# A change to a kernel

A Trainium2 kernel in raw Bass. Each change is traced through the code before it is run; then its result is given, and at the end why.

## The inputs

From the reference program:

~~~python
kernel_name = 'mk_seq_preln_d1_jaxref_r8_5f08cf'
~~~

The reference program's inputs, by name, type and shape:

~~~text
L0_attn_x: float32 [4, 1024, 128]
L0_attn_W_in: float32 [8, 16, 64]
L0_attn_conv_w: float32 [8, 32, 4]
L0_attn_conv_b: float32 [8, 32]
L0_attn_W_xp: float32 [8, 32, 33]
L0_attn_W_dt: float32 [8, 1, 32]
L0_attn_b_dt: float32 [8, 32]
L0_attn_A_log: float32 [8, 32, 16]
L0_attn_Dp: float32 [8, 32]
L0_attn_W_out: float32 [8, 32, 16]
L0_ffn_Wr: float32 [128, 8]
L0_ffn_br: float32 [8]
L0_ffn_W1: float32 [8, 128, 256]
L0_ffn_b1: float32 [8, 256]
L0_ffn_W2: float32 [8, 256, 128]
L0_ffn_b2: float32 [8, 128]
~~~

## The kernel

This version passes the check below. Parts that the changes do not touch are left out, as marked.

~~~python
from contextlib import ExitStack
import concourse.bass as bass
from concourse import mybir
F32 = mybir.dt.float32
BF16 = mybir.dt.bfloat16
ALU = mybir.AluOpType
ACT = mybir.ActivationFunctionType
AX_X = mybir.AxisListType.X
P = 128
H = 8
DH = P // H
NT, NS, NQ = 2, 4, 4
DI = NT * NS * NQ
DT = NS * NQ
N = 16
E = 8
HID = 256
TOK = 512
SEQ = 1024
TT = TOK // P
TAPS = 4
# ... lines 22 to 30 stand in the diff
K_ORD = K_HM2 + H
K_END = K_ORD + TT * E
C_CW, C_CB = 0, NT * TAPS
C_XP = C_CB + NT
C_BDT = C_XP + NT * XP
# ... lines 36 to 41 stand in the diff
    n_chunks = x.shape[0] // TOK
    n_pairs = n_chunks // 2
    ctx = ExitStack()
    with ctx:
        def sb(name, shape, dt=F32):
            return ctx.enter_context(nc.sbuf_tensor(name, shape, dt))
        def sem(name):
            return ctx.enter_context(nc.semaphore(name))
# ... lines 50 to 58 left out
        w1 = sb("w1", [P, E, HID])
        b1 = sb("b1", [P, E * 2])
        w2 = sb("w2", [P, E, 2, P])
        b2 = sb("b2", [E, P])
# ... lines 63 to 68 left out
        minus_half = sb("minus_half", [P, TT])
# ... lines 70 to 78 left out
        xc = sb("xc", [P, 2, NT, TOK])
# ... lines 80 to 82 left out
        val = sb("val", [P, 2, NT, TOK])
        pieces = sb("pieces", [P, 3, 2, NT, TOK], BF16)
# ... lines 85 to 90 left out
        yg = sb("yg", [P, NT, TOK])
        xres = sb("xres", [P, TT, P])
        x2 = sb("x2", [P, TT, P])
        st6c = sb("st6c", [P, TT, 6])
        mvc = sb("mvc", [P, TT, 2])
        varc = sb("varc", [P, TT])
        rstdc = sb("rstdc", [P, TT])
        xn2 = sb("xn2", [P, TT, P])
        xn2T = sb("xn2T", [P, TOK])
        lg = sb("lg", [P, TT, E])
# ... lines 101 to 106 left out
        shifted = sb("shifted", [P, TT, E])
        expo = sb("expo", [P, TT, E])
        masked = sb("masked", [P, TT, E])
        total = sb("total", [P, TT])
        inv = sb("inv", [P, TT])
        gates = sb("gates", [P, TT, E])
        gT = sb("gT", [E, TOK])
        hid = sb("hid", [P, 2, 2, TOK])
        acc = sb("acc", [P, TT, P])
        ps_dt = [ctx.enter_context(nc.psum_tensor(f"ps_dt{i}", [P, TOK], F32)) for i in range(2)]
        ps_dx = [ctx.enter_context(nc.psum_tensor(f"ps_dx{i}", [P, TOK], F32)) for i in range(2)]
        ps_y = ctx.enter_context(nc.psum_tensor("ps_y", [P, TOK], F32))
        ps_a = ctx.enter_context(nc.psum_tensor("ps_a", [P, TOK], F32))
        ps_c = [ctx.enter_context(nc.psum_tensor(f"ps_c{i}", [P, TOK], F32)) for i in range(2)]
        ident = cst[:, K_ID:K_ID + P]
# ... lines 122 to 124 left out
        order = cst[:, K_ORD:K_ORD + TT * E].rearrange("p (t e) -> p t e", t=TT)
# ... lines 126 to 143 left out
        s_bc = sem("bc_ready")
        s_spa = sem("softplus_act")
        s_dt = sem("dt_ready")
        s_dx = sem("dtx_ready")
        s_pc = sem("pieces_act")
        s_re = sem("pieces_pool")
        s_sk = sem("stack_loaded")
# ... lines 151 to 163 left out
        s_st2 = sem("c_stats")
        s_rs2 = sem("c_rstd")
        s_xn2 = sem("c_normalized")
        s_t2 = sem("xn2_transposed")
        s_x2T = sem("xn2T_ready")
        s_lo = sem("router_full")
        s_rt = sem("routing_steps")
        s_ex = sem("router_exp")
# ... lines 172 to 178 stand in the diff
        s_ad = sem("expert_added")
        s_ao = sem("acc_parts")
        s_out = sem("out_stored")
        R_STEPS = 18
# ... lines 183 to 188 stand in the diff
            step(1, 0, None, 1)
            with eng.Fori(0, n_pairs - 1) as k:
                step(2 * k + 2, 2 * k + 1, 2 * k, 0)
                step(2 * k + 3, 2 * k + 2, 2 * k + 1, 1)
            step(None, n_chunks - 1, n_chunks - 2, 0)
            step(None, None, n_chunks - 1, 1)
        def nonneg(eng, s, value):
            if isinstance(value, int) and value <= 0:
                return
            eng.wait_ge(s, value)
        @block.sync
        def _(sp):
            sp.dma_start(cst[:, :], consts).then_inc(s_w1, 16)
            sp.dma_start(chn[:, :], chan).then_inc(s_w1, 16)
            sp.dma_start(win_c[:, :], w_in).then_inc(s_w1, 16)
            sp.dma_start(wdt_b[:, :], w_dt.partition_broadcast(P)).then_inc(s_w1, 16)
            sp.dma_start(alog[:, :], a_log).then_inc(s_w1, 16)
            sp.dma_start(w1[:, :, :], w_1.rearrange("e d h -> d e h")).then_inc(s_w2, 16)
            sp.dma_start(w2[:, :, :, :], w_2.rearrange("e (k h) d -> h e k d", h=P)).then_inc(s_w2, 16)
            sp.dma_start(wr[:, :], w_r).then_inc(s_w2, 16)
            sp.dma_start(br[:, :], b_r).then_inc(s_w2, 16)
            sp.dma_start(b1[:, :], b_1).then_inc(s_w2, 16)
            sp.dma_start(b2[:, :], b_2).then_inc(s_w2, 16)
            def load(dst, c, done):
                rows = x[bass.ds(c * TOK, TOK), :].rearrange("(t p) c -> p t c", p=P)
                sp.dma_start(dst[:, :, :], rows).then_inc(done, 16)
            def step(ca, cb, cc, par):
                if ca is not None:
# ... lines 217 to 225 stand in the diff
                if cc is not None:
                    sp.wait_ge(s_ad, 1 + E * (cc + 1))
                    rows = out[bass.ds(cc * TOK, TOK), :].rearrange("(t p) c -> p t c", p=P)
                    sp.dma_start(rows, acc[:, :, :]).then_inc(s_out, 16)
                    sp.wait_ge(s_out, 16 * (cc + 1))
                    if not (isinstance(cc, int) and cc == n_chunks - 1):
                        load(xres, cc + 1, s_xr)
# ... lines 233 to 236 left out
        def _(pool):
            def product(c, i, par):
                n = DI * c + i
                pool.wait_ge(s_h, n + 1)
                if i % NS == 0:
                    nonneg(pool, s_y, NR * c + i // NS - 1)
                if i == 0:
                    pool.wait_ge(s_bc, 2 * c + 2)
                pool.tensor_tensor(prod[:, n_mod(i), :], state[:, n_mod(i), :], bc[:, par, 1, :],
                                   ALU.mult).then_inc(s_pr, 1)
# ... lines 247 to 253 stand in the diff
                            g = i // NS
# ... lines 255 to 290 stand in the diff
                pool.tensor_tensor(yg[:, T, :], yg[:, T, :], sz[:, par, T, :], ALU.mult).then_inc(s_yg, 1)
            pool.wait_ge(s_sel, 1)
            steps(pool, step)
        @block.scalar
        def _(act):
            act.wait_ge(s_w1, 16 * SMALL)
            act.preload_act_table_set("natural_log_exp_and_others")
            act.activation(pos_a[:, :], alog[:, :], ACT.Exp).then_inc(s_apos, 1)
            def decays(c, i):
                n = DI * c + i
                T, q, s = channel(i)
                d = DT * T + NQ * s + q
                act.wait_ge(s_bdt, n + 1)
                nonneg(act, s_h, n - RING + 1)
                act.activation(decay[:, n_mod(i), :], ps_dt[i % 2][:, :], ACT.Exp,
                               scale=neg_a[:, d:d + 1]).then_inc(s_de, 1)
            def a_copy(dst, job, c, done):
                act.wait_ge(s_ta, 9 * c + job + 1)
                act.activation(dst, ps_a[:, :], ACT.Copy).then_inc(done, 1)
# ... lines 310 to 316 stand in the diff
                nonneg(act, s_dt, 2 * c + T)
                act.activation(soft[:, :], val[:, 0, T, :], ACT.Abs).then_inc(s_spa, 1)
                act.wait_ge(s_spa, 8 * c + 4 * T + 2)
                act.activation(soft[:, :], soft[:, :], ACT.Exp, scale=-1.0).then_inc(s_spa, 1)
                act.wait_ge(s_spa, 8 * c + 4 * T + 3)
                act.activation(soft[:, :], soft[:, :], ACT.Ln, bias=1.0).then_inc(s_spa, 1)
            def relu(c, e, half):
# ... lines 324 to 330 stand in the diff
                    nonneg(act, s_xn, TT * ca)
# ... lines 332 to 352 stand in the diff
                                    nonneg(act, s_yg, 2 * (ca - 1))
                                act.activation(sz[:, par, T, :], ps_a[:, :], ACT.Silu).then_inc(s_sz, 1)
# ... lines 355 to 398 stand in the diff
        def _(pe):
            pe.wait_ge(s_w1, 16 * SMALL)
            pe.wait_ge(s_sel, 1)
            pe.wait_ge(s_wmix, 1)
            def bcast(c, i, w, par):
                n = DI * c + i
                T, q, s = channel(i)
                if w == 0:
                    nonneg(pe, s_de, n - 1)
                    bank, done = ps_dt[i % 2], s_bdt
                else:
                    nonneg(pe, s_dr, n - 1)
                    bank, done = ps_dx[i % 2], s_bdx
                pe.matmul(bank[:, :], sel[:, q, :], stack[:, par, s, w, T, :],
                          start=True, stop=True).then_inc(done, 1)
            def y_group(c, g):
                q = g % NQ
                pe.wait_ge(s_pr, DI * c + NS * g + NS)
                if q == 0:
                    nonneg(pe, s_ys, 2 * c + g // NQ)
                for s in range(NS):
                    mm = pe.matmul(ps_y[32 * s:32 * s + 32, :], ysel[:, q, :], prod[:, n_mod(NS * g + s), :],
                                   start=(q == 0), stop=(q == NQ - 1))
                mm.then_inc(s_y, 1)
            def project(weights, rhs):
                for j, (a, b) in enumerate(zip(weights, rhs)):
# ... lines 425 to 548 stand in the diff
                        stage_c(cc, i)
            win2 = win[:, :, :].rearrange("p (m e) h -> p m (e h)", m=4)
            wbc2 = wbc[:, :, :, :, :].rearrange("p b t h n -> p b t (h n)")
            wdt2 = wdt[:, :, :, :, :].rearrange("p k t d h -> p k t (d h)")
            wout2 = wout[:, :, :, :].rearrange("p t h i -> p t (h i)")
            steps(pe, step)
        @block.vector
        def _(dve):
            dve.wait_ge(s_w1, 16 * SMALL)
            dve.memset(ones[:, :], 1.0)
            dve.memset(minus_half[:, :], -0.5)
# ... lines 560 to 563 left out
            for T in range(NT):
# ... lines 565 to 568 left out
                for T2 in range(NT):
                    dve.scalar_tensor_tensor(
# ... lines 571 to 573 left out
                        op0=ALU.mult, op1=ALU.mult)
                last = dve.tensor_tensor(
                    wout[:, T, :, :],
                    chn[:, C_WO + T * DH:C_WO + (T + 1) * DH].unsqueeze(1).to_broadcast([P, H, DH]),
                    head_of_ch.unsqueeze(2).to_broadcast([P, H, DH]), ALU.mult)
            last.then_inc(s_wmix, 1)
            dve.wait_ge(s_apos, 1)
# ... lines 581 to 586 stand in the diff
                nonneg(dve, s_h, n - 3)
                dve.tensor_tensor(drive[:, i % 4, :], ps_dx[i % 2][:, :], bc[:, par, 0, :],
                                  ALU.mult).then_inc(s_dr, 1)
            def scan(c, i, par):
                n = DI * c + i
# ... lines 592 to 602 left out
                dve.tensor_tensor_scan(state[:, n_mod(i), :], decay[:, n_mod(i), :], drive[:, i % 4, :],
                                       initial, ALU.mult, ALU.add).then_inc(s_h, 1)
            def carries(c, i):
                return half(c, NR) + i // NS + 1
            def half(c, per):
# ... lines 608 to 610 left out
            def stats(src, st, m, v, done, c, k):
# ... lines 612 to 617 left out
                if k == 2:
                    dve.wait_ge(done, 9 * c + 2 * TT)
                    dve.tensor_scalar(v[:, :], m[:, :, 1], EPS, None, ALU.add).then_inc(done, 1)
            def normalize(src, m, r, dst, done):
                for t in range(TT):
                    dve.tensor_scalar(dst[:, t, :], src[:, t, :], m[:, t, 0:1], r[:, t:t + 1],
                                      ALU.subtract, ALU.mult).then_inc(done, 1)
            def conv(c, k):
                for T in range(NT):
                    taps = chn[:, C_CW + TAPS * T + k:C_CW + TAPS * T + k + 1]
                    src = xin[:, T, k:k + TOK]
                    if k == 0:
                        dve.wait_ge(s_xin, 2 * c + T + 1)
                        if T == 0:
                            nonneg(dve, s_xc, 2 * c)
                        dve.tensor_scalar(cv[:, T, :], src, taps, chn[:, C_CB + T:C_CB + T + 1],
                                          ALU.mult, ALU.add).then_inc(s_cv, 1)
                    else:
                        dve.wait_ge(s_cv, 8 * c + 2 * k + T - 1)
                        dve.scalar_tensor_tensor(out=cv[:, T, :], in0=src, scalar=taps, in1=cv[:, T, :],
                                                 op0=ALU.mult, op1=ALU.add).then_inc(s_cv, 1)
            def softplus(c, T):
                dve.wait_ge(s_spa, 8 * c + 4 * T + 4)
                dve.scalar_tensor_tensor(out=val[:, 0, T, :], in0=val[:, 0, T, :], scalar=0.0, in1=soft[:, :],
                                         op0=ALU.max, op1=ALU.add).then_inc(s_dt, 1)
            def skip(c, T, par):
# ... lines 644 to 646 left out
                dve.scalar_tensor_tensor(out=yg[:, T, :], in0=xc[:, par, T, :],
                                         scalar=chn[:, C_DP + T:C_DP + T + 1], in1=ps_y[:, :],
                                         op0=ALU.mult, op1=ALU.add).then_inc(s_ys, 1)
            def over_e(ap):
                return ap.unsqueeze(2).to_broadcast([P, TT, E])
            def routing(c, k):
                base = R_STEPS * c
                if k > 0:
                    dve.wait_ge(s_rt, base + k)
                if k == 0:
                    dve.wait_ge(s_lo, c + 1)
                    op = dve.tensor_copy(lg[:, :, :], ps_c[0][:, 0:TT * E].rearrange("p (t e) -> p t e", t=TT))
                elif k == 1:
                    op = dve.tensor_reduce(top[:, 0, :], lg[:, :, :], AX_X, ALU.max)
                elif k == 2:
                    op = dve.tensor_tensor(eq[:, 0, :, :], lg[:, :, :], over_e(top[:, 0, :]), ALU.is_equal)
                elif k == 3:
                    op = dve.tensor_tensor(eq[:, 0, :, :], eq[:, 0, :, :], order, ALU.mult)
                elif k == 4:
                    op = dve.tensor_reduce(first[:, 0, :], eq[:, 0, :, :], AX_X, ALU.max)
                elif k == 5:
                    op = dve.tensor_tensor(pick[:, 0, :, :], eq[:, 0, :, :], over_e(first[:, 0, :]), ALU.is_equal)
                elif k == 6:
                    op = dve.scalar_tensor_tensor(out=lg2[:, :, :], in0=pick[:, 0, :, :], scalar=-BIG,
                                                  in1=lg[:, :, :], op0=ALU.mult, op1=ALU.add)
                elif k == 7:
                    op = dve.tensor_reduce(top[:, 1, :], lg2[:, :, :], AX_X, ALU.max)
                elif k == 8:
                    op = dve.tensor_tensor(eq[:, 1, :, :], lg2[:, :, :], over_e(top[:, 1, :]), ALU.is_equal)
                elif k == 9:
                    op = dve.tensor_tensor(eq[:, 1, :, :], eq[:, 1, :, :], order, ALU.mult)
                elif k == 10:
                    op = dve.tensor_reduce(first[:, 1, :], eq[:, 1, :, :], AX_X, ALU.max)
                elif k == 11:
                    op = dve.tensor_tensor(shifted[:, :, :], lg[:, :, :], over_e(top[:, 0, :]), ALU.subtract)
                elif k == 12:
                    op = dve.tensor_tensor(pick[:, 1, :, :], eq[:, 1, :, :], over_e(first[:, 1, :]), ALU.is_equal)
                elif k == 13:
                    op = dve.tensor_tensor(both[:, :, :], pick[:, 0, :, :], pick[:, 1, :, :], ALU.add)
                elif k == 14:
                    dve.wait_ge(s_ex, c + 1)
                    op = dve.tensor_tensor(masked[:, :, :], expo[:, :, :], both[:, :, :], ALU.mult)
                elif k == 15:
                    op = dve.tensor_reduce(total[:, :], masked[:, :, :], AX_X, ALU.add)
                elif k == 16:
                    op = dve.reciprocal(inv[:, :], total[:, :])
                elif k == 17:
                    op = dve.tensor_tensor(gates[:, :, :], masked[:, :, :], over_e(inv[:, :]), ALU.mult)
# ... lines 695 to 783 stand in the diff
                            fill_a(ca, i, k, par)
# ... lines 785 to 795 stand in the diff
    import numpy as np
    import concourse.bacc as bacc
    from concourse.bass_utils import run_bass_kernel_spmd
# ... lines 799 to 837 left out
~~~

## The check

Each version is built for the chip and then run in the instruction-level simulator with its race detector on. The run must end, and the outputs must be finite and agree with the reference within bounds. A version can fail by a data race, a semaphore race, a deadlock, NaN or inf, wrong values, a read of memory that it has not written, or a refusal by the build. The simulator fills memory that was never written with NaN and refuses most reads of bytes that still belong to an earlier tile. The race detector takes semaphore waits and drains, with what follows from them, as order. Queue order serves between TensorE's matmuls and transposes, except in the row-tile case below; on another engine it does not order a compute instruction's write after an earlier compute instruction's read, whatever the distance. It also counts as data races, when nothing orders them, two engines on one PSUM bank and 32-partition quadrant, reads included; two matmuls from different row tiles of one tiling mode into one bank and quadrant; and two Pool instructions in which different Q7 cores both read or both write the same 16 partitions, the cores being counted from each operand's start partition. A wait on an engine's compute instruction covers its earlier compute instructions. Most reads of SBUF or PSUM bytes last written under another tensor's name are refused, padding included.

## Change 1, to the kernel above

~~~diff
--- before.py
+++ after.py
@@ -22,9 +22,15 @@
 EPS = 1e-5
 XP = 1 + 2 * N
 RING = 8
-SHIFT = 2
 LOOK = 3
 BIG = 3.0e38
+A_STAT, A_NORM, A_TURN, A_IN, A_CONV, A_SILU = 2, 4, 5, 6, 8, 12
+A_BC, A_DT, A_SPLIT = 13, 15, 17
+C_SKIP, C_OUT, C_NORM, C_TURN, C_ROUTE, C_GATES, C_BIAS = 2, 4, 6, 7, 9, 20, 22
+Y_AT = 6
+EXPERTS_AT = 10
+UNIT, LEVEL, Y_TIME = 0.85, 1.75, 0.9
+TAKEN = {A_SILU: 2.0, A_BC: 1.7, A_BC + 1: 1.7, A_DT: 1.7, A_DT + 2: 1.7}
 K_ID, K_SEL, K_YSEL = 0, 128, 128 + NQ * P
 K_HM1 = K_YSEL + NQ * 32
 K_HM2 = K_HM1 + H
@@ -36,6 +42,20 @@
 C_DP = C_BDT + NT
 C_WO = C_DP + NT
 C_END = C_WO + NT * DH
+def expert_slots():
+    order = [("hidden", 0, 0), ("hidden", 0, 1)]
+    for e in range(E):
+        order += [("hidden", e + 1, 0)] * (e + 1 < E) + [("out", e, 0)]
+        order += [("hidden", e + 1, 1)] * (e + 1 < E) + [("out", e, 1)]
+    slots = {i: [] for i in range(DI)}
+    room, n = 0.0, 0
+    for i in range(EXPERTS_AT, DI):
+        room += LEVEL - TAKEN.get(i, 0.0) - (Y_TIME if i % NS == Y_AT % NS else 0.0)
+        while n < len(order) and (room >= UNIT or i == DI - 1):
+            slots[i].append(order[n])
+            room -= UNIT
+            n += 1
+    return slots
 def channel(i):
     return i // DT, i % DT // NS, i % NS
 def build(nc, x, consts, chan, w_in, w_dt, a_log, w_r, b_r, w_1, b_1, w_2, b_2, out):
@@ -172,7 +192,7 @@
         s_gt = sem("gates_transposed")
         s_gT = sem("gT_ready")
         s_b2 = sem("b2_full")
-        s_ai = sem("acc_started")
+        s_ai = sem("b2_added")
         s_l1 = sem("hidden_full")
         s_re1 = sem("relu_ready")
         s_l2 = sem("expert_full")
@@ -183,6 +203,7 @@
         SMALL = 5
         FFN = 6
         NR = DI // NS
+        units = expert_slots()
         block = ctx.enter_context(nc.Block())
         def steps(eng, step):
             step(0, None, None, 0)
@@ -217,9 +238,9 @@
                     nonneg(sp, s_bdx, DI * (ca - 1))
                     for piece in range(3):
                         if piece < 2:
-                            sp.wait_ge(s_pc, 4 * ca + 2 * piece + 2)
+                            sp.wait_ge(s_pc, 8 * ca + 6 + 2 * piece)
                         else:
-                            sp.wait_ge(s_re, 4 * ca + 4)
+                            sp.wait_ge(s_re, 8 * ca + 8)
                         for s in range(NS):
                             sp.dma_start(stack[32 * piece:32 * piece + 32, par, s, :, :, :],
                                          pieces[32 * s:32 * s + 32, piece, :, :, :]).then_inc(s_sk, 16)
@@ -247,7 +268,6 @@
             def step(ca, cb, cc, par):
                 bpar = 1 - par
                 for i in range(DI):
-                    j = i - SHIFT
                     if cb is not None:
                         product(cb, i, bpar)
                         if bpar == 0 and i % NS == NS - 1:
@@ -255,36 +275,37 @@
                             r = n_mod(i - NS + 1)
                             pool.tensor_copy(carry[:, NS * g:NS * g + NS],
                                              state[:, r:r + NS, TOK - 1]).then_inc(s_ca, 1)
-                        if i == 20:
+                        if i == 28:
                             gate(cb, 0, bpar)
+                    if cc is not None:
+                        if i == C_SKIP:
+                            gate(cc, 1, par)
+                        if i == C_NORM:
+                            pool.wait_ge(s_st2, 9 * cc + 9)
+                            pool.tensor_tensor(rstdc[:, :], varc[:, :], minus_half[:, :], ALU.pow).then_inc(s_rs2, 1)
                     if ca is not None:
-                        if j == 1:
+                        if i == A_STAT + 1:
                             pool.wait_ge(s_st, 9 * ca + 9)
                             pool.tensor_tensor(rstd[:, :], var[:, :], minus_half[:, :], ALU.pow).then_inc(s_rs, 1)
-                        if j == 17:
-                            pool.wait_ge(s_dt, 2 * ca + 2)
-                            nonneg(pool, s_re, 4 * ca)
-                            pool.tensor_tensor(val[:, 1, :, :], val[:, 0, :, :], xc[:, par, :, :],
-                                               ALU.mult).then_inc(s_dx, 1)
-                        if j in (18, 19):
-                            w = j - 18
-                            if w == 0:
-                                pool.wait_ge(s_dx, ca + 1)
-                            pool.wait_ge(s_pc, 4 * ca + w + 1)
-                            pool.tensor_tensor(val[:, w, :, :], val[:, w, :, :], pieces[:, 0, w, :, :],
-                                               ALU.subtract).then_inc(s_re, 1)
-                        if j in (21, 22):
-                            w = j - 21
-                            pool.wait_ge(s_re, 4 * ca + w + 1)
-                            pool.wait_ge(s_pc, 4 * ca + 2 + w + 1)
-                            pool.tensor_tensor(pieces[:, 2, w, :, :], val[:, w, :, :], pieces[:, 1, w, :, :],
-                                               ALU.subtract).then_inc(s_re, 1)
-                    if cc is not None:
-                        if i == 2:
-                            gate(cc, 1, par)
-                        if i == 6:
-                            pool.wait_ge(s_st2, 9 * cc + 9)
-                            pool.tensor_tensor(rstdc[:, :], varc[:, :], minus_half[:, :], ALU.pow).then_inc(s_rs2, 1)
+                        for T in range(NT):
+                            k = i - A_SPLIT - 5 * T
+                            if k == 0:
+                                pool.wait_ge(s_dt, 2 * ca + T + 1)
+                                pool.tensor_tensor(val[:, 1, T, :], val[:, 0, T, :], xc[:, par, T, :],
+                                                   ALU.mult).then_inc(s_dx, 1)
+                            if k in (1, 2):
+                                w = k - 1
+                                if w == 0:
+                                    pool.wait_ge(s_dx, 2 * ca + T + 1)
+                                pool.wait_ge(s_pc, 8 * ca + 4 * T + w + 1)
+                                pool.tensor_tensor(val[:, w, T, :], val[:, w, T, :], pieces[:, 0, w, T, :],
+                                                   ALU.subtract).then_inc(s_re, 1)
+                            if k in (3, 4):
+                                w = k - 3
+                                pool.wait_ge(s_re, 8 * ca + 4 * T + w + 1)
+                                pool.wait_ge(s_pc, 8 * ca + 4 * T + 2 + w + 1)
+                                pool.tensor_tensor(pieces[:, 2, w, T, :], val[:, w, T, :], pieces[:, 1, w, T, :],
+                                                   ALU.subtract).then_inc(s_re, 1)
             def gate(c, T, par):
                 pool.wait_ge(s_ys, 2 * c + T + 1)
                 pool.wait_ge(s_sz, 2 * c + 2)
@@ -310,7 +331,7 @@
             def softplus(c, T):
                 act.wait_ge(s_ta, 9 * c + 7 + T + 1)
                 if T == 0:
-                    nonneg(act, s_re, 4 * c)
+                    nonneg(act, s_re, 8 * c)
                 act.activation(val[:, 0, T, :], ps_a[:, :], ACT.Identity,
                                bias=chn[:, C_BDT + T:C_BDT + T + 1]).then_inc(s_spa, 1)
                 act.wait_ge(s_spa, 8 * c + 4 * T + 1)
@@ -324,7 +345,7 @@
                 act.wait_ge(s_l1, 2 * E * c + 2 * e + half + 1)
                 if e >= 2:
                     act.wait_ge(s_l2, E * c + e - 1)
-                act.activation(hid[:, e % 2, half, :], ps_c[l1_bank(e, half)][:, :], ACT.Relu,
+                act.activation(hid[:, e % 2, half, :], ps_c[0][:, :], ACT.Relu,
                                bias=b1[:, 2 * e + half:2 * e + half + 1]).then_inc(s_re1, 1)
             def step(ca, cb, cc, par):
                 if ca is not None:
@@ -332,21 +353,32 @@
                     rows = x[bass.ds(ca * TOK, TOK), :].rearrange("(t p) c -> p t c", p=P)
                     act.dma_start(xt[:, :, :], rows).then_inc(s_x, 16)
                 for i in range(DI):
-                    j = i - SHIFT
-                    if cb is not None:
-                        if i == 0:
-                            decays(cb, 0)
-                        if i + 1 < DI:
-                            decays(cb, i + 1)
+                    if cb is not None and i + 1 < DI:
+                        decays(cb, i + 1)
+                    if ca is not None and i == DI - 1:
+                        decays(ca, 0)
+                    if cc is not None:
+                        if i == C_TURN:
+                            act.wait_ge(s_t2, cc + 1)
+                            act.activation(xn2T[:, :], ps_c[0][:, :], ACT.Copy).then_inc(s_x2T, 1)
+                        if i == C_ROUTE + 4:
+                            act.wait_ge(s_rt, R_STEPS * cc + 12)
+                            act.activation(expo[:, :, :], shifted[:, :, :], ACT.Exp).then_inc(s_ex, 1)
+                        if i == C_GATES:
+                            act.wait_ge(s_gt, cc + 1)
+                            act.activation(gT[:, :], ps_a[0:E, :], ACT.Copy).then_inc(s_gT, 1)
+                        for kind, e, half in units[i]:
+                            if kind == "hidden":
+                                relu(cc, e, half)
                     if ca is not None:
-                        if j == 3:
+                        if i == A_TURN:
                             a_copy(xnT[:, :], 0, ca, s_xnT)
-                        if j == 4:
+                        if i == A_IN:
                             act.wait_ge(s_pad, ca + 1)
                             a_copy(xin[:, 0, TAPS - 1:], 1, ca, s_xin)
-                        if j == 5:
+                        if i == A_IN + 1:
                             a_copy(xin[:, 1, TAPS - 1:], 2, ca, s_xin)
-                        if j == 8:
+                        if i == A_SILU:
                             for T in range(NT):
                                 act.wait_ge(s_ta, 9 * ca + 3 + T + 1)
                                 if T == 0:
@@ -355,44 +387,28 @@
                                 act.wait_ge(s_cv, 8 * ca + 7 + T)
                                 act.activation(xc[:, par, T, :], cv[:, T, :], ACT.Silu).then_inc(s_xc, 1)
                             act.preload_act_table_set("natural_log_exp_and_others")
-                        if j == 10:
+                        if i == A_BC:
                             nonneg(act, s_pr, DI * (ca - 1))
                             a_copy(bc[:, par, 0, :], 5, ca, s_bc)
-                        if j == 11:
+                        if i == A_BC + 1:
                             a_copy(bc[:, par, 1, :], 6, ca, s_bc)
-                        if j == 13:
-                            softplus(ca, 0)
-                        if j == 15:
-                            softplus(ca, 1)
-                        if j in (16, 18):
-                            w = (j - 16) // 2
-                            nonneg(act, s_sk, 16 * 12 * ca)
-                            if w == 0:
-                                act.wait_ge(s_dt, 2 * ca + 2)
-                            else:
-                                act.wait_ge(s_dx, ca + 1)
-                            act.activation(pieces[:, 0, w, :, :], val[:, w, :, :], ACT.Copy).then_inc(s_pc, 1)
-                        if j in (19, 20):
-                            w = j - 19
-                            act.wait_ge(s_re, 4 * ca + w + 1)
-                            act.activation(pieces[:, 1, w, :, :], val[:, w, :, :], ACT.Copy).then_inc(s_pc, 1)
-                    if cc is not None:
-                        if i == 8:
-                            act.wait_ge(s_t2, cc + 1)
-                            act.activation(xn2T[:, :], ps_c[1][:, :], ACT.Copy).then_inc(s_x2T, 1)
-                        if i == 9:
-                            relu(cc, 0, 0)
-                        if i == 10:
-                            relu(cc, 0, 1)
-                        if i == 13:
-                            act.wait_ge(s_rt, R_STEPS * cc + 12)
-                            act.activation(expo[:, :, :], shifted[:, :, :], ACT.Exp).then_inc(s_ex, 1)
-                        if i == 15:
-                            act.wait_ge(s_gt, cc + 1)
-                            act.activation(gT[:, :], ps_c[1][0:E, :], ACT.Copy).then_inc(s_gT, 1)
-                        if 17 <= i < 31:
-                            e = 1 + (i - 17) // 2
-                            relu(cc, e, (i - 17) % 2)
+                        if i in (A_DT, A_DT + 2):
+                            softplus(ca, (i - A_DT) // 2)
+                        for T in range(NT):
+                            k = i - A_SPLIT - 5 * T
+                            if k in (0, 1):
+                                w = k
+                                if (w, T) == (0, 0):
+                                    nonneg(act, s_sk, 16 * 12 * ca)
+                                if w == 0:
+                                    act.wait_ge(s_dt, 2 * ca + T + 1)
+                                else:
+                                    act.wait_ge(s_dx, 2 * ca + T + 1)
+                                act.activation(pieces[:, 0, w, T, :], val[:, w, T, :], ACT.Copy).then_inc(s_pc, 1)
+                            if k in (2, 3):
+                                w = k - 2
+                                act.wait_ge(s_re, 8 * ca + 4 * T + w + 1)
+                                act.activation(pieces[:, 1, w, T, :], val[:, w, T, :], ACT.Copy).then_inc(s_pc, 1)
             act.wait_ge(s_aneg, 1)
             steps(act, step)
         @block.tensor
@@ -425,124 +441,117 @@
                     mm = pe.matmul(ps_a[:, :], a, b, start=(j == 0), stop=(j == len(weights) - 1))
                 mm.then_inc(s_ta, 1)
             def stage_a(c, i, par):
-                j = i - SHIFT
                 xcs = [xc[:, par, T, :] for T in range(NT)]
-                if j == 3:
+                if i == A_TURN:
                     nonneg(pe, s_spa, 8 * c)
+                    nonneg(pe, s_ai, c - 1)
                     pe.wait_ge(s_xn, TT * (c + 1))
                     for t in range(TT):
                         mm = pe.transpose(ps_a[:, t * P:(t + 1) * P], xn[:, t, :], ident)
                     mm.then_inc(s_ta, 1)
-                if j == 4:
+                if i == A_IN:
                     pe.wait_ge(s_xnT, c + 1)
                     project([win2[:, 0, :]], [xnT[:, :]])
-                if j == 5:
+                if i == A_IN + 1:
                     pe.wait_ge(s_xin, 2 * c + 1)
                     project([win2[:, 1, :]], [xnT[:, :]])
-                if j == 6:
+                if i == A_IN + 2:
                     pe.wait_ge(s_xin, 2 * c + 2)
                     project([win2[:, 2, :]], [xnT[:, :]])
-                if j == 8:
+                if i == A_SILU:
                     pe.wait_ge(s_sz, 2 * c + 1)
                     project([win2[:, 3, :]], [xnT[:, :]])
-                if j == 10:
+                if i == A_BC:
                     pe.wait_ge(s_sz, 2 * c + 2)
                     pe.wait_ge(s_xc, 2 * c + 2)
                     project([wbc2[:, 0, T, :] for T in range(NT)], xcs)
-                if j == 11:
+                if i == A_BC + 1:
                     pe.wait_ge(s_bc, 2 * c + 1)
                     project([wbc2[:, 1, T, :] for T in range(NT)], xcs)
-                if j == 12:
+                if i == A_DT:
                     pe.wait_ge(s_bc, 2 * c + 2)
                     project([wdt2[:, T, 0, :] for T in range(NT)], xcs)
-                if j == 14:
+                if i == A_DT + 2:
                     pe.wait_ge(s_spa, 8 * c + 1)
                     project([wdt2[:, T, 1, :] for T in range(NT)], xcs)
             def hidden(c, e, half):
-                bank = ps_c[l1_bank(e, half)]
-                pe.matmul(bank[:, :], w1[:, e, half * P:(half + 1) * P], xn2T[:, :],
+                if (e, half) != (0, 0):
+                    pe.wait_ge(s_re1, 2 * E * c + 2 * e + half)
+                pe.matmul(ps_c[0][:, :], w1[:, e, half * P:(half + 1) * P], xn2T[:, :],
                           start=True, stop=True).then_inc(s_l1, 1)
-            def expert_out(c, e):
-                pe.wait_ge(s_re1, 2 * E * c + 2 * e + 2)
-                bank = ps_c[l2_bank(e)]
-                for t in range(TT):
+            def expert_out(c, e, part):
+                if part == 0:
+                    pe.wait_ge(s_re1, 2 * E * c + 2 * e + 2)
+                    if e == 0:
+                        pe.wait_ge(s_rt, R_STEPS * c + 1)
+                    else:
+                        pe.wait_ge(s_ad, 1 + E * c + e)
+                for t in range(2 * part, 2 * part + 2):
                     for half in range(2):
-                        mm = pe.matmul(bank[:, t * P:(t + 1) * P], hid[:, e % 2, half, t * P:(t + 1) * P],
+                        mm = pe.matmul(ps_c[1][:, t * P:(t + 1) * P], hid[:, e % 2, half, t * P:(t + 1) * P],
                                        w2[:, e, half, :], start=(half == 0), stop=(half == 1))
-                mm.then_inc(s_l2, 1)
+                if part == 1:
+                    mm.then_inc(s_l2, 1)
             def stage_c(c, i):
-                if i == 1:
+                if i == C_SKIP - 1:
                     y_group(c, NR - 1)
-                if i == 4:
+                if i == C_OUT:
                     pe.wait_ge(s_yg, 2 * c + 2)
                     pe.wait_ge(s_ad, 1 + E * c)
                     for t in range(TT):
                         for T in range(NT):
-                            mm = pe.matmul(ps_c[0][:, t * P:(t + 1) * P], yg[:, T, t * P:(t + 1) * P],
+                            mm = pe.matmul(ps_c[1][:, t * P:(t + 1) * P], yg[:, T, t * P:(t + 1) * P],
                                            wout2[:, T, :], start=(T == 0), stop=(T == NT - 1))
                     mm.then_inc(s_op, 1)
-                if i == 7:
+                if i == C_TURN:
                     pe.wait_ge(s_xn2, TT * (c + 1))
                     for t in range(TT):
-                        mm = pe.transpose(ps_c[1][:, t * P:(t + 1) * P], xn2[:, t, :], ident)
+                        mm = pe.transpose(ps_c[0][:, t * P:(t + 1) * P], xn2[:, t, :], ident)
                     mm.then_inc(s_t2, 1)
-                if i == 8:
+                if i == C_ROUTE:
                     pe.wait_ge(s_x2T, c + 1)
                     pe.wait_ge(s_x2, c + 1)
                     if isinstance(c, int):
                         pe.wait_ge(s_w2, 16 * FFN)
                     for t in range(TT):
-                        cols = ps_c[0][:, t * E:(t + 1) * E]
+                        cols = ps_c[1][:, t * E:(t + 1) * E]
                         pe.matmul(cols, xn2T[:, t * P:(t + 1) * P], wr[:, :], start=True, stop=False)
                         mm = pe.matmul(cols, ones[:, :], br[:, :], start=False, stop=True)
                     mm.then_inc(s_lo, 1)
-                    hidden(c, 0, 0)
-                if i == 9:
-                    pe.wait_ge(s_rt, R_STEPS * c + 1)
-                    hidden(c, 0, 1)
-                if i == 14:
+                if i == C_GATES:
                     pe.wait_ge(s_rt, R_STEPS * (c + 1))
-                    pe.wait_ge(s_re1, 2 * E * c + 1)
+                    pe.wait_ge(s_spa, a_done(c, 8, 5))
                     for t in range(TT):
-                        mm = pe.matmul(ps_c[1][0:E, t * P:(t + 1) * P], gates[:, t, :], ident, start=True, stop=True)
+                        mm = pe.matmul(ps_a[0:E, t * P:(t + 1) * P], gates[:, t, :], ident, start=True, stop=True)
                     mm.then_inc(s_gt, 1)
-                if i == 15:
+                if i == C_BIAS:
                     pe.wait_ge(s_gT, c + 1)
-                    pe.wait_ge(s_re1, 2 * E * c + 2)
                     for t in range(TT):
-                        mm = pe.matmul(ps_c[0][:, t * P:(t + 1) * P], gT[:, t * P:(t + 1) * P], b2[:, :],
+                        mm = pe.matmul(ps_a[:, t * P:(t + 1) * P], gT[:, t * P:(t + 1) * P], b2[:, :],
                                        start=True, stop=True)
                     mm.then_inc(s_b2, 1)
-                if 16 <= i < 30:
-                    e = (i - 16) // 2
-                    if i % 2 == 0:
-                        if e >= 1:
-                            pe.wait_ge(s_ad, 1 + E * c + e)
-                        hidden(c, e + 1, 0)
-                        if e == 0:
-                            pe.wait_ge(s_ai, c + 1)
-                        expert_out(c, e)
-                    else:
-                        pe.wait_ge(s_re1, 2 * E * c + 2 * (e + 1) + 1)
-                        hidden(c, e + 1, 1)
-                if i == 31:
-                    pe.wait_ge(s_ad, 1 + E * c + E - 1)
-                    expert_out(c, E - 1)
+                for kind, e, half in units[i]:
+                    (hidden if kind == "hidden" else expert_out)(c, e, half)
+            def a_done(c, per, at):
+                if isinstance(c, int) and c + 2 >= n_chunks:
+                    return per * n_chunks
+                return per * (c + 2) + at
             def step(ca, cb, cc, par):
                 bpar = 1 - par
-                if cb is not None:
-                    pe.wait_ge(s_sk, 16 * 12 * (cb + 1))
-                    for i in range(LOOK):
-                        bcast(cb, i, 0, bpar)
-                    bcast(cb, 0, 1, bpar)
                 for i in range(DI):
                     if cb is not None:
                         if i + LOOK < DI:
                             bcast(cb, i + LOOK, 0, bpar)
                         if i + 1 < DI:
                             bcast(cb, i + 1, 1, bpar)
-                        if i >= 6 and (i - 6) % NS == 0:
-                            y_group(cb, (i - 6) // NS)
+                        if i >= Y_AT and (i - Y_AT) % NS == 0:
+                            y_group(cb, (i - Y_AT) // NS)
+                    if ca is not None and i + LOOK >= DI:
+                        if i + LOOK == DI:
+                            pe.wait_ge(s_sk, 16 * 12 * (ca + 1))
+                        bcast(ca, i + LOOK - DI, 0, par)
+                        if i == DI - 1:
+                            bcast(ca, 0, 1, par)
                     if ca is not None:
                         stage_a(ca, i, par)
                     if cc is not None:
@@ -581,6 +590,7 @@
             dve.tensor_scalar(neg_a[:, :], pos_a[:, :], -1.0, None, ALU.mult).then_inc(s_aneg, 1)
             dve.wait_ge(s_aneg, 1)
             dve.memset(both[:, :, :], 0.0).then_inc(s_ad, 1)
+            dve.memset(inv[:, :], 0.0).then_inc(s_ai, 1)
             def drives(c, i, par):
                 n = DI * c + i
                 dve.wait_ge(s_bdx, n + 1)
@@ -695,89 +705,96 @@
                 op.then_inc(s_rt, 1)
             def add_expert(c, e):
                 dve.wait_ge(s_l2, E * c + e + 1)
-                if e > 0:
+                if e == 0:
+                    dve.wait_ge(s_rt, R_STEPS * (c + 1))
+                    before = x2
+                else:
                     dve.wait_ge(s_ad, 1 + E * c + e)
-                else:
-                    dve.wait_ge(s_ai, c + 1)
-                bank = ps_c[l2_bank(e)]
+                    before = acc
+                if e == last_out(C_BIAS - 1) + 1:
+                    dve.wait_ge(s_ai, c + 2)
                 for t in range(TT):
-                    op = dve.scalar_tensor_tensor(out=acc[:, t, :], in0=bank[:, t * P:(t + 1) * P],
-                                                  scalar=gates[:, t, e:e + 1], in1=acc[:, t, :],
+                    op = dve.scalar_tensor_tensor(out=acc[:, t, :], in0=ps_c[1][:, t * P:(t + 1) * P],
+                                                  scalar=gates[:, t, e:e + 1], in1=before[:, t, :],
                                                   op0=ALU.mult, op1=ALU.add)
                 op.then_inc(s_ad, 1)
+            def add_bias(c, e):
+                dve.wait_ge(s_b2, c + 1)
+                dve.wait_ge(s_ad, 1 + E * c + e + 1)
+                dve.tensor_tensor(acc[:, :, :], ps_a[:, :].rearrange("p (t d) -> p t d", t=TT),
+                                  acc[:, :, :], ALU.add).then_inc(s_ai, 1)
+            def last_out(i):
+                return max(e for j in range(i + 1) for kind, e, half in units[j] if (kind, half) == ("out", 1))
             def fill_a(c, i, k, par):
-                j = i - SHIFT
-                if j == 0 and k == 0:
+                if i == A_STAT and k == 0:
                     dve.wait_ge(s_x, 16 * (c + 1))
                     stats(xt, st6, mv, var, s_st, c, 0)
-                if j == 0 and k == 1:
+                if i == A_STAT and k == 1:
                     stats(xt, st6, mv, var, s_st, c, 1)
-                if j == 1 and k == 0:
+                if i == A_STAT + 1 and k == 0:
                     stats(xt, st6, mv, var, s_st, c, 2)
-                if j == 2 and k == 1:
+                if i == A_NORM and k == 1:
                     dve.wait_ge(s_rs, c + 1)
                     nonneg(dve, s_ta, 9 * (c - 1) + 1)
                     normalize(xt, mv, rstd, xn, s_xn)
-                if j == 3 and k == 0:
+                if i == A_TURN and k == 0:
                     nonneg(dve, s_cv, 8 * c)
                     if par == 0:
                         dve.memset(xin[:, :, 0:TAPS - 1], 0.0).then_inc(s_pad, 1)
                     else:
                         dve.tensor_copy(xin[:, :, 0:TAPS - 1], xin[:, :, TOK:TOK + TAPS - 1]).then_inc(s_pad, 1)
-                if j in (6, 7):
-                    if j == 6 and k == 0:
+                if A_CONV <= i < A_CONV + TAPS and k == 1:
+                    if i == A_CONV:
                         dve.wait_ge(s_pad, c + 1)
-                    conv(c, 2 * (j - 6) + k)
-                if j in (14, 16) and k == 1:
-                    softplus(c, (j - 14) // 2)
+                    conv(c, i - A_CONV)
+                if i in (A_DT + 1, A_DT + 3) and k == 1:
+                    softplus(c, (i - A_DT - 1) // 2)
             def fill_c(c, i, k, par):
-                if i == 2 and k == 0:
+                if i == C_SKIP and k == 0:
                     skip(c, 1, par)
-                if i == 5:
+                if i == C_OUT + 1:
                     if k == 0:
                         dve.wait_ge(s_op, c + 1)
                         dve.wait_ge(s_xr, 16 * (c + 1))
-                        dve.tensor_tensor(x2[:, :, :], ps_c[0][:, :].rearrange("p (t d) -> p t d", t=TT),
+                        dve.tensor_tensor(x2[:, :, :], ps_c[1][:, :].rearrange("p (t d) -> p t d", t=TT),
                                           xres[:, :, :], ALU.add).then_inc(s_x2, 1)
                     else:
                         dve.wait_ge(s_x2, c + 1)
                         stats(x2, st6c, mvc, varc, s_st2, c, 0)
-                if i == 6:
+                if i == C_NORM:
                     stats(x2, st6c, mvc, varc, s_st2, c, 1 + k)
-                if i == 7 and k == 0:
+                if i == C_NORM + 1 and k == 0:
                     dve.wait_ge(s_rs2, c + 1)
                     normalize(x2, mvc, rstdc, xn2, s_xn2)
-                if 9 <= i < 9 + R_STEPS // 4:
-                    routing(c, 4 * (i - 9) + 2 * k)
-                    routing(c, 4 * (i - 9) + 2 * k + 1)
-                if i == 13:
+                if C_ROUTE <= i < C_ROUTE + R_STEPS // 4:
+                    routing(c, 4 * (i - C_ROUTE) + 2 * k)
+                    routing(c, 4 * (i - C_ROUTE) + 2 * k + 1)
+                if i == C_ROUTE + 4:
                     routing(c, 16 + k)
-                if i == 16 and k == 0:
-                    dve.wait_ge(s_b2, c + 1)
-                    dve.tensor_tensor(acc[:, :, :], ps_c[0][:, :].rearrange("p (t d) -> p t d", t=TT),
-                                      x2[:, :, :], ALU.add).then_inc(s_ai, 1)
-                if 17 <= i < 31 and i % 2 == 1 and k == 1:
-                    add_expert(c, (i - 17) // 2)
-                if i == 31 and k == 1:
-                    add_expert(c, E - 1)
+                if i == C_BIAS and k == 1:
+                    add_bias(c, last_out(C_BIAS - 1))
+                if k == 1:
+                    for kind, e, half in units[i]:
+                        if (kind, half) == ("out", 1):
+                            add_expert(c, e)
             def step(ca, cb, cc, par):
                 bpar = 1 - par
-                if cb is not None:
-                    dve.wait_ge(s_bc, 2 * cb + 1)
-                    drives(cb, 0, bpar)
                 for i in range(DI):
                     for k in range(2):
-                        if ca is not None and (i, k) == (SHIFT, 1):
+                        if ca is not None and (i, k) == (A_STAT, 1):
                             dve.wait_ge(s_st, 9 * ca + TT)
-                        if cc is not None and (i, k) == (6, 0):
+                        if cc is not None and (i, k) == (C_NORM, 0):
                             dve.wait_ge(s_st2, 9 * cc + TT)
                         if cb is not None:
                             if k == 0 and i + 1 < DI:
                                 drives(cb, i + 1, bpar)
                             if k == 1:
                                 scan(cb, i, bpar)
-                                if i == 19:
+                                if i == 24:
                                     skip(cb, 0, bpar)
+                        if ca is not None and (i, k) == (DI - 1, 0):
+                            dve.wait_ge(s_bc, 2 * ca + 1)
+                            drives(ca, 0, par)
                         if cc is not None:
                             fill_c(cc, i, k, par)
                         if ca is not None:
@@ -785,11 +802,6 @@
             steps(dve, step)
 def n_mod(i):
     return i % RING
-def l1_bank(e, half):
-    job = (3, 4)[half] if e == 0 else (3 * e + 4, 3 * e + 6)[half]
-    return job % 2
-def l2_bank(e):
-    return (3 * e + 8 if e < E - 1 else 28) % 2
 def kernel(L0_attn_x, L0_attn_W_in, L0_attn_conv_w, L0_attn_conv_b, L0_attn_W_xp, L0_attn_W_dt,
            L0_attn_b_dt, L0_attn_A_log, L0_attn_Dp, L0_attn_W_out, L0_ffn_Wr, L0_ffn_br, L0_ffn_W1,
            L0_ffn_b1, L0_ffn_W2, L0_ffn_b2):
~~~

### Trace

1. Diff in order.
 - Constants: `SHIFT` is replaced by slot names and load figures.
 - `expert_slots()` spreads `hidden` and `out` jobs over slots 10 to 31.
 - `s_ai` is renamed, gets a first increment from `dve.memset(inv...)`, then one per `add_bias`.
 - sync: piece waits become 8 per chunk (`s_pc`, `s_re`).
 - Pool: the val/pieces work is split per T, and gate 0 moves to i 28.
 - ACT: relu reads `ps_c[0]`; gT comes from `ps_a`; slots are renamed; `decays(ca, 0)` runs at i 31.
 - PE: hidden goes to `ps_c[0]`, experts to `ps_c[1]`, out-projection and router logits to `ps_c[1]`, the xn2 transpose to `ps_c[0]`, gates and bias to `ps_a`; bcasts of the next chunk move to i 29 to 31.
 - DVE: `add_expert` starts from x2, `add_bias` is new, x2 reads `ps_c[1]`; `drives(ca, 0)` runs at i 31.
 - `l1_bank` and `l2_bank` are removed.

2. Do the split pieces keep their counts? With `A_SPLIT` 17, ACT increments `s_pc` in the order: T=0 piece 0 (1, 2), T=0 piece 1 (3, 4), T=1 piece 0 (5, 6), T=1 piece 1 (7, 8). Sync waits `8 * ca + 6 + 2 * piece`, that is 6 for piece 0 and 8 for piece 1. `s_re` reaches 8 after the last subtract at i 26. All counts agree.

3. Pool lost `nonneg(pool, s_re, 4 * ca)` in front of its `val[:, 1]` write. Who orders it after the previous chunk's subtracts? It waits `s_dt` 2ca+T+1; the DVE softplus follows `s_spa`, and ACT's first Identity waits `nonneg(act, s_re, 8 * c)`. That chain covers Pool's earlier reads.

4. Next-chunk prologue: at i 29 PE waits `s_sk` for `16 * 12 * (ca + 1)`. The stack DMAs need `s_pc` and `s_re` at 8ca+8, produced by slot 26, and those need PE projections only up to slot 17. No cycle is seen. `drives(ca, 0)` at (31, 0) needs `s_h` at DI*ca-3, while scan 30 is already issued. `decays(ca, 0)` follows `decays(cb, 31)` in index order. These hold.

5. `ps_a` shared by stages a and c. Gates at i 20 wait `a_done(c, 8, 5)`, that is `s_spa` 8(c+2)+5, the Identity copy of the T=1 dt job issued at i 17; that is the last stage-a reader. Bias at i 22 waits `s_gT`. `add_bias` for c raises `s_ai` to c+2. The next `A_TURN`, for chunk c+3, waits `s_ai` at c+2. In the last step ca is None; gates then wait `s_rt` of R_STEPS*(c+1), increments of DVE instructions issued after the earlier `add_bias`. The bank is guarded.

6. hid and relu. Hidden (e, half) waits `s_re1` 2Ec+2e+half, the previous relu; expert_out waits 2Ec+2e+2; relu for e >= 2 waits `s_l2` Ec+e-1, which is expert e-2. For e < 2 the `s_l1` wait covers PE's earlier expert matmuls. The xn2 transpose into `ps_c[0]` follows expert 7 of the previous chunk on PE, which waited for all 16 relus. Sound.

7. `ps_c[1]`. The out-projection waits `s_ad` 1+Ec; the router waits `s_x2`. Expert 0 waits `pe.wait_ge(s_rt, R_STEPS * c + 1)`, the completion of routing step 0, on the premise that step 0 reads the logits in that bank. Does it? The printed `routing` lies outside every hunk and still has `op = dve.tensor_copy(lg[:, :, :], ps_c[0][:, 0:TT * E]...)`. The router now writes `cols = ps_c[1][:, t * E:(t + 1) * E]`. So the reader stays on bank `ps_c[0]` while the logits are in `ps_c[1]`.

8. What does `ps_c[0]` hold at that read? Step 0 waits `s_lo` c+1. PE issued the router after waiting `s_x2T`, so the xn2 transpose is complete and its ACT reader finished. The next writer is `hidden(c, 0, 0)`. Slot: at i 10, room is 1.75 - 0.9 = 0.85 (10 % 4 == 2), compared with UNIT 0.85; at the latest the job falls in slot 11 if rounding were unfavourable.

9. Is that matmul ordered after DVE's read? `hidden` waits `s_re1` only `if (e, half) != (0, 0)`, so this one has no wait of its own. PE waits between router and hidden:
 - At i 10, `bcast(cb, 11, 1)` waits `s_dr` DI*cb+10, drives 0 to 9. DVE issues drives 10 at (9, 0) before `fill_c` runs routing 0, so even slot 11's `s_dr` +11 stops at drives 10.
 - `bcast(cb, 13, 0)` waits `s_de` +12, decays 0 to 11; the last of these needs only `s_h` +4, scans 0 to 3.
 - `y_group(cb, 1)` at i 10 waits `s_pr` +8, products 0 to 7, hence scans to 7. Routing 0 comes after scan 8.
 - Stage a has no job at 10 or 11; `A_SILU` is 12.
None covers routing 0, issued at (9, 0).

10. In the old code the logits were in bank 0, `hidden(c, 0, 0)` went to `l1_bank(0, 0)` = 3 % 2 = 1, and `hidden(c, 0, 1)` waited `s_rt` R*c+1. That wait now stands only in `expert_out`, guarding the other bank. So PE's write of all of `ps_c[0]` and DVE's read of its first 32 columns are unordered, in the same bank and all quadrants. The Trainium skill's PSUM page states that a TensorE write and a VectorE access on one bank and quadrant collide and are not arbitrated.

11. The values are wrong too: lg takes transposed xn2 columns or hidden values, finite, and the top-2 choice and gates follow them. That would show only in the final comparison.

12. Remaining: x2 is read by `add_expert` e 0 after `s_rt` R*(c+1); `add_bias` waits `s_ad` of the last finished expert and the next expert waits `s_ai` c+2, so acc is serial. The `inv` memset is covered by later DVE waits before its reciprocal. No further fault is found.

13. Weighing: the stale bank in routing step 0 yields an unordered PE write against a DVE read in the first step with a stage c, on every schedule as far as waits go. The wrong logits follow from the same line but are found only at the end. The forecast is a data race on `ps_c[0]`, with wrong values second.

Verdict before the run: it fails with a data race (chance of passing: 3 in 100).

### Result

The version deadlocked.

~~~text
DeadlockException: Deadlock detected!
simulate(): machine quiescent with 43 timeline(s) still parked — deadlock:
  core 0 I-1077: parked on SemWait { wait: SyncWait { sync_type: semaphore, id: 122, ant_name: Some("pieces_pool"), wait_mode: sem_ge_imm, wait_value: Some(13), wait_reg: None }, receive_overhead_ns: 8 }
  core 0 I-2274: parked on SemWait { wait: SyncWait { sync_type: semaphore, id: 132, ant_name: Some("y_skip"), wait_mode: sem_ge_imm, wait_value: Some(1), wait_reg: None }, receive_overhead_ns: 29 }
  core 0 I-305: parked on SemWait { wait: SyncWait { sync_type: semaphore, id: 128, ant_name: Some("state_ready"), wait_mode: sem_ge_im
~~~

## Trying a fix

PE is parked on `y_skip` (`s_ys`) at 1: `y_group(0, 4)`, slot 22, awaits `skip(0, 0)`. The change moved that from slot 19 to after scan 24. But `drives(0, 24)`, issued at (23, 0), needs `bcast(0, 24, 1)`, which PE issues in slot 23, behind the parked `y_group`. So DVE stops after scan 22 and Pool's product 23 lacks `s_h` 24. Pool therefore never gives `pieces_pool` 13 (8 + 4 + 1), the ACT wait of slot 24. The third entry, on `state_ready`, is cut; it fits Pool. The skip must precede slot 23 and follow group 3 of slot 18. Slot 20 does both and keeps a later placing. Separately, trace steps 7 to 10 hold: routing step 0 still reads `ps_c[0]`, so it needs bank 1.

~~~diff
--- before.py
+++ after.py
@@ -666,5 +666,5 @@
                 if k == 0:
                     dve.wait_ge(s_lo, c + 1)
-                    op = dve.tensor_copy(lg[:, :, :], ps_c[0][:, 0:TT * E].rearrange("p (t e) -> p t e", t=TT))
+                    op = dve.tensor_copy(lg[:, :, :], ps_c[1][:, 0:TT * E].rearrange("p (t e) -> p t e", t=TT))
                 elif k == 1:
                     op = dve.tensor_reduce(top[:, 0, :], lg[:, :, :], AX_X, ALU.max)
@@ -791,5 +791,5 @@
                             if k == 1:
                                 scan(cb, i, bpar)
-                                if i == 24:
+                                if i == 20:
                                     skip(cb, 0, bpar)
                         if ca is not None and (i, k) == (DI - 1, 0):
~~~

At slot 20 the skip needs only group 3, which PE issues in slot 18, and drives up to 21, whose broadcast is in slot 21 or earlier; so group 4 finds `s_ys` at 1. No count changes. With `ps_c[1]`, the existing `s_rt` wait of expert 0 orders the logits' reader, and `hidden(c, 0, 0)` no longer meets it. The remaining risk is a fault in the steps with a stage c, which the deadlock kept from running. Chance of passing: 85 in 100.

The patched version passed the check.

The run confirms that the two hunks together pass; neither was run alone, and the patched version was not run on a chip. The patch cures both faults and adds no wait; it gives up four of the five slots by which the change postponed the skip. By the order of the calls, slot 19 would serve too. "needs only group 3" leaves out `xc`, which the skip also reads, and guesses at its left-out waits.

## Why change 1 failed

The deciding rule is in the code: each engine meets its waits in its own stream's order. PE's wait for the job that frees `ps_y` stands at g = 4, where `q == 0`, so the skip may rest only on what PE issues before that point. At `if i == 19:` it did.

The routing line has another rule: a bank's reader has to move with its writer. Before the change router and reader shared `ps_c[0]`, and the next matmul into that bank, `hidden(c, 0, 1)`, stood behind `s_rt`. The PSUM collision that step 10 names is the reason to keep that order.

A chip would hang on the cycle too; the Trainium skill's hang guide lists unsatisfiable semaphore waits as a cause.

The trace in hindsight. No step visited the change of `if i == 19:` to `if i == 24:`; step 1's DVE line omits it. Step 4 says "No cycle is seen" after looking only at the prologue at slots 29 to 31, never at `y_group` 4 against the skip. Projections up to slot 17 are also not all that the pieces need from PE: Pool issues its slot 23 subtract behind product 23, which waits for scan 23, and DVE issues that scan behind drives 24, which needs a broadcast of slot 23. The printed lines `if q == 0`, `drives(cb, i + 1, bpar)`, `dve.wait_ge(s_bdx, n + 1)` and `bcast(cb, i + 1, 1, bpar)`, read with the two slots of `y_group` 4 and the skip, were enough to find the cycle.

Step 12's "No further fault is found" does not hold: the moved skip is a further fault. Step 13's forecast is false. The stale bank needs a stage c, but `step(1, 0, None, 1)` has `cc` None and already hangs, so that race was never reached.

Steps 7 to 10 did find a separate defect by the code, in routing step 0. No run showed its race or wrong values.

To carry over. When a change moves a job that another engine waits for to a later slot, find the slot of that wait, and check, through every engine between, whether the job can still be reached with only what the waiting engine issued before that wait. A job that frees a PSUM bank for its next writer is one such case.
